# A change to a kernel

A Trainium2 kernel in raw Bass for eight cores. Each change is traced through the code before it is run; then its result is given, and at the end why.

## The inputs

The reference program's inputs, by name, type and shape, before any split over the cores:

~~~text
dense_ctx: float32 [1024, 16]
ids: int32 [1024, 32]
tbl_0: float32 [125000, 64]
tbl_1: float32 [1000, 64]
tbl_2: float32 [125000, 64]
tbl_3: float32 [12500, 64]
tbl_4: float32 [125000, 64]
tbl_5: float32 [12500, 64]
tbl_6: float32 [1250, 64]
tbl_7: float32 [1000, 64]
tbl_8: float32 [12500, 64]
tbl_9: float32 [1000, 64]
tbl_10: float32 [12500, 64]
tbl_11: float32 [1000, 64]
tbl_12: float32 [12500, 64]
tbl_13: float32 [1250, 64]
tbl_14: float32 [1250, 64]
tbl_15: float32 [12500, 64]
tbl_16: float32 [12500, 64]
tbl_17: float32 [1000, 64]
tbl_18: float32 [12500, 64]
tbl_19: float32 [1250, 64]
tbl_20: float32 [1250, 64]
tbl_21: float32 [1000, 64]
tbl_22: float32 [1250, 64]
tbl_23: float32 [1250, 64]
tbl_24: float32 [1250, 64]
tbl_25: float32 [1250, 64]
tbl_26: float32 [1000, 64]
tbl_27: float32 [1000, 64]
tbl_28: float32 [1000, 64]
tbl_29: float32 [1000, 64]
tbl_30: float32 [1000, 64]
tbl_31: float32 [1000, 64]
W_top1: float32 [512, 512]
b_top1: float32 [512]
W_top2: float32 [512, 256]
b_top2: float32 [256]
W_top3: float32 [256, 1]
L0_rec_W: float32 [496, 64, 64]
~~~

## The kernel

This version passes the check below.

~~~python
from contextlib import ExitStack
from typing import NamedTuple
import concourse.bass as bass
from concourse import mybir
FP32 = mybir.dt.float32
INT32 = mybir.dt.int32
ALU = mybir.AluOpType
ACT = mybir.ActivationFunctionType
AXIS = mybir.AxisListType
CORES = 8
BATCH, FIELDS, DIM, DENSE = 1024, 32, 64, 16
HID1, HID2 = 512, 256
PART = 128
ROWS = BATCH // CORES
PAIRS = FIELDS * (FIELDS - 1) // 2
FEATURES = PAIRS + DENSE
KT = FEATURES // PART
O1 = HID1 // PART
O2 = HID2 // PART
BANK = 512
BANK_PAIRS = BANK // DIM
BLOCKS = FIELDS // 2
assert ROWS == PART and FEATURES == KT * PART
COLUMN_PARTS = (0, 2)
PICK_PAIRS = ((30, 31), (28, 29), (26, 27), (17, 21))
LATE_TABLES, LATE_STEP = 2, 2
CHUNK, CHUNKS, SHIFT = 4, 250, 2
GROUPS = 2
HOLDERS = CHUNKS // GROUPS
SPLIT = 112
UNPAUSED, PAUSE = 3, 470
RING = 3
PROD_RING = 8
MOVED_BLOCK = 8
ROW_FULL = ((8, 0),)
ROW_ACT = 4
SUM_LAG = 1
Z_LAG = 4
QUADS, QUAD = 4, 32
TILE_PIECES = PART // 2
ADD_LAG = RING
W_FIRST, W_CHUNK = (6,), 8
EARLY_TURNS = 6
GATHER_BOUND = 9
FILL_BLOCKS = range(8, 11)
TURN_AHEAD = 1
COPY_AHEAD = 2
PICKS = [f for pair in PICK_PAIRS for f in pair]
PICKED = len(PICKS)
PICK_FIRST = min(PICKS)
SMALL = FIELDS - PICK_FIRST
GATHERED = [f for f in reversed(range(FIELDS)) if f not in PICKS]
def pair_row(i, j):
    return i * (2 * FIELDS - i - 1) // 2 + j - i - 1
class Step:
    def __init__(self, number, block, j, count, pieces, banks, fields, column):
        self.number, self.block, self.j, self.count, self.pieces = number, block, j, count, pieces
        self.banks, self.fields, self.column = banks, fields, column
        self.near = fields is not None
        self.act = 0 if column else min(ROW_ACT, count) if count == BANK_PAIRS and not self.near else count
        self.places = []
        self.base = None
    def pairs_of_bank(self, bank):
        if self.near:
            return [pair_row(f - 1, f) for f in self.fields]
        return [pair_row(2 * self.block + bank, self.j + k) for k in range(self.count)]
def near_step(number, block, blocks):
    fields = [2 * m + 1 for m in sorted(blocks)]
    return Step(number, block, None, len(fields), [(0, 0, f - 1, f, 1) for f in fields], 1, fields, False)
def by_columns(block, number, count):
    if count < BANK_PAIRS:
        return block in COLUMN_PARTS
    return (block, number) not in ROW_FULL
class Piece(NamedTuple):
    step: int
    bank: int
    n: int
    quad: int
    tile: int
    q: int
def plan():
    steps = []
    for m in reversed(range(BLOCKS)):
        if m == 0:
            steps.append(near_step(len(steps), 0, (0, 1)))
        for n, j in enumerate(range(2 * m + 2, FIELDS, BANK_PAIRS)):
            count = min(BANK_PAIRS, FIELDS - j)
            half = 1 if m == MOVED_BLOCK and n == 0 else 0
            steps.append(Step(len(steps), m, j, count, [(0, half, 2 * m, j, count), (1, 1, 2 * m + 1, j, count)], 2, None,
                              by_columns(m, n, count)))
        if m == MOVED_BLOCK:
            steps.append(near_step(len(steps), m, range(MOVED_BLOCK, BLOCKS)))
        if m == 2:
            steps.append(near_step(len(steps), m, range(2, MOVED_BLOCK)))
    halves, features = ([], []), []
    for step in steps:
        for bank, half, i, j, count in step.pieces:
            step.places.append(len(halves[half]))
            halves[half].extend(pair_row(i, j + k) for k in range(count))
        if not step.column:
            step.base = len(features)
            for bank in range(step.banks):
                features += step.pairs_of_bank(bank)
    assert len(halves[0]) == len(halves[1]) == PAIRS // 2
    assert sorted(halves[0] + halves[1]) == list(range(PAIRS))
    features += range(PAIRS, FEATURES)
    columns = [step.number for step in steps if step.column]
    groups = [tuple(columns[n:n + 2]) for n in range(0, len(columns), 2)]
    pieces, filled = [], [0, 0]
    for group in groups:
        first = 0 if filled[0] <= filled[1] else 1
        those = []
        for s, side in zip(group, (first, 1 - first)):
            for n in range(steps[s].count // 2):
                those += [Piece(s, bank, n, 2 * side + bank, *divmod(filled[side] + n, QUAD // 2)) for bank in range(2)]
            filled[side] += steps[s].count // 2
        pieces += sorted(those, key=lambda p: (p.tile, p.q, p.quad))
    assert len(pieces) % TILE_PIECES == 0 and filled[0] == filled[1] and len(features) % PART == 0
    assert all(a.tile <= b.tile for a, b in zip(pieces, pieces[1:]))
    return halves, steps, features, pieces, groups
HALVES, STEPS, FEATURES_OF_Z, PIECES, GROUPS_OF_TWO = plan()
HALF_PAIRS = PAIRS // 2
NSTEPS = len(STEPS)
ROW_STEPS = [s for s, step in enumerate(STEPS) if not step.column]
COLUMN_STEPS = [s for s, step in enumerate(STEPS) if step.column]
DVE_SUMS = [s for s in ROW_STEPS if STEPS[s].act < STEPS[s].count]
ZT = len(PIECES) // TILE_PIECES
LAST_PIECES = [PIECES[TILE_PIECES * (k + 1) - 1] for k in range(ZT)]
ADDED_GROUPS = [g for g in GROUPS_OF_TWO if not any(p.step in g for p in LAST_PIECES)]
ZK = len(FEATURES_OF_Z) // PART
assert ZT + ZK == KT
def w1_loads():
    loads = []
    for s, step in enumerate(STEPS):
        for bank in range(step.banks):
            rows = step.pairs_of_bank(bank)
            if step.column:
                p = next(p for p in PIECES if p.step == s and p.bank == bank)
                loads.append((ZK + p.tile, QUAD * p.quad + 2 * p.q, step.count, rows[0]))
                continue
            at = step.base + bank * step.count
            for k in range(step.count):
                tile, part = divmod(at + k, PART)
                if k and not step.near and part:
                    loads[-1] = loads[-1][:2] + (loads[-1][2] + 1, loads[-1][3])
                else:
                    loads.append((tile, part, 1, rows[k]))
    loads.append((ZK - 1, PART - DENSE, DENSE, PAIRS))
    assert sum(n for _, _, n, _ in loads) == FEATURES
    return loads
W1_LOADS = w1_loads()
def group_of(s):
    return next(g for g in GROUPS_OF_TWO if s in g)
def first_step(m):
    return next(s for s, step in enumerate(STEPS) if step.block == m)
def fill_columns(s):
    step = STEPS[s]
    if s == 0 or step.near and step.block == MOVED_BLOCK:
        return 384
    return 256 if step.block in FILL_BLOCKS and s == first_step(step.block) else 0
def last_step_of_z(k):
    return max(s for s in ROW_STEPS if STEPS[s].base < PART * (k + 1))
def w_loads():
    ends, at = [], 0
    for n in W_FIRST:
        at += n
        ends.append(at)
    while at < HALF_PAIRS:
        at = min(at + W_CHUNK, HALF_PAIRS)
        ends.append(at)
    return list(zip([0] + ends, ends))
W_LOADS = w_loads()
def load_of(place):
    return next(n for n, (first, end) in enumerate(W_LOADS) if first <= place < end)
def transposes():
    uses = [(0, "x", BLOCKS - 1)]
    for m in reversed(range(BLOCKS - 1)):
        at = first_step(m)
        uses.append((at if m >= BLOCKS - GATHER_BOUND else at - TURN_AHEAD, "x", m))
    uses += [(min(last_step_of_z(k) + Z_LAG, NSTEPS), "z", k) for k in range(ZK)]
    return sorted(uses, key=lambda u: u[0])
TRANSPOSES = transposes()
FIELD_USE = {m: u for u, (_, what, m) in enumerate(TRANSPOSES) if what == "x"}
TILE_USE = {k: u for u, (_, what, k) in enumerate(TRANSPOSES) if what == "z"}
def turn_bank(u):
    return u % 2 if u < EARLY_TURNS else 0
def freed_by(u):
    return max((v for v in range(u) if turn_bank(v) == turn_bank(u)), default=None)
def act_copies():
    copies = [(at, "turn", u) for u, (at, _, _) in enumerate(TRANSPOSES)]
    for k in range(ZT):
        copies.append((min(group_of(LAST_PIECES[k].step)[-1] + ADD_LAG + 1, NSTEPS + 1), "tile", k))
    return sorted(copies, key=lambda c: c[0])
COPIES = act_copies()
def build(nc, ids, dense, tables, W, W_top1, b_top1, W_top2, b_top2, W_top3, y):
    with ExitStack() as ctx:
        def sb(name, shape, dt=FP32):
            return ctx.enter_context(nc.sbuf_tensor(name, shape, dt))
        def ps(name, shape):
            return ctx.enter_context(nc.psum_tensor(name, shape, FP32))
        def sem(name):
            return ctx.enter_context(nc.semaphore(name))
        assert all(tables[f].shape[0] == CHUNK * CHUNKS for f in PICKS) and CHUNK == 4 == 1 << SHIFT
        ids_sb = sb("ids_sb", [PART, FIELDS], INT32)
        parts = sb("parts", [PART, 2, SMALL], INT32)
        parts_f = sb("parts_f", [PART, 2, SMALL])
        chunk_of = sb("chunk_of", [PART, GROUPS])
        place_of = sb("place_of", [PART, CHUNK])
        mask = sb("mask", [PART, SMALL, CHUNK])
        whole = sb("whole", [PART, PICKED, GROUPS, CHUNK * DIM])
        hot = sb("hot", [PART, PICKED, GROUPS, ROWS])
        rows = sb("rows", [PART, FIELDS, DIM])
        x_stat = sb("x_stat", [PART, BLOCKS, ROWS])
        x_moved = sb("x_moved", [PART, ROWS])
        w = sb("w", [PART, HALF_PAIRS * DIM])
        prod = sb("prod", [PART, PROD_RING, 2, BANK_PAIRS, DIM])
        z = sb("z", [PART, PART * ZK])
        zT = sb("zT", [PART, KT, ROWS])
        adder = sb("adder", [PART, 2 * QUAD - 2])
        h1T = sb("h1T", [PART, O1, ROWS])
        h2T = sb("h2T", [PART, O2, ROWS])
        w1 = sb("w1", [PART, KT, HID1])
        w2 = sb("w2", [PART, O1, HID2])
        w3 = sb("w3", [PART, O2])
        b1 = sb("b1", [PART, O1])
        b2 = sb("b2", [PART, O2])
        ident = sb("ident", [PART, PART])
        y_sb = sb("y_sb", [1, ROWS])
        pause = sb("pause", [PART, len(GATHERED) - UNPAUSED, PAUSE])
        left = ps("left", [PART, RING, 2, BANK_PAIRS, DIM])
        turned = ps("turned", [PART, 2, BANK // ROWS, ROWS])
        ends = left[:, :, :, :, :].rearrange("p r h n e -> p r h (n e)")[:, :, :, 0:ROWS]
        h1_acc = [ends[:, (NSTEPS + o // 2) % RING, o % 2, :] for o in range(O1)]
        h2_slot = (NSTEPS + 2) % RING
        h2_acc = ends[:, h2_slot, :, :]
        zt_acc = turned[:, 1, :, :]
        y_acc = turned[0:1, 0, 0, :]
        spread = [turned[:, 0, :, :], turned[:, 1, :, :]]
        spread += [left[:, r, 1, :, :].rearrange("p n e -> p (n e)").rearrange("p (n b) -> p n b", b=ROWS) for r in (2, 1)]
        spread = [bank[0:HOLDERS, 0:2, :] for bank in spread]
        found_banks = ((0, 0), (0, 1), (1, 0), (2, 0))
        found = [left[:, r, h, :, :].rearrange("p (f q) e -> p f q e", q=CHUNK) for r, h in found_banks]
        ids_in, ids_split, ids_cast = sem("ids_in"), sem("ids_split"), sem("ids_cast")
        chunk_numbers, place_numbers = sem("chunk_numbers"), sem("place_numbers")
        whole_in = [sem(f"whole_in{n}") for n in range(PICKED)]
        spread_ready, hot_made, mask_made = sem("spread_ready"), sem("hot_made"), sem("mask_made")
        found_ready, masked, halved_pick, picked = sem("found_ready"), sem("masked"), sem("halved_pick"), sem("picked")
        fields_in = [sem(f"fields_in{m}") for m in range(GATHERED[0] // 2 + 1)]
        w_in = [sem(f"w_in{n}") for n in range(len(W_LOADS))]
        w1_in, w2_in, w3_in = sem("w1_in"), sem("w2_in"), sem("w3_in")
        dense_in, b1_in, b2_in = sem("dense_in"), sem("b1_in"), sem("b2_in")
        ident_zeroed, ident_made = sem("ident_zeroed"), sem("ident_made")
        turned_ready, turned_copied = sem("turned_ready"), sem("turned_copied")
        left_ready, prod_ready = sem("left_ready"), sem("prod_ready")
        adder_zeroed, adder_made = sem("adder_zeroed"), sem("adder_made")
        added, tile_ready, tile_copied = sem("added"), sem("tile_ready"), sem("tile_copied")
        act_summed, dve_summed = sem("act_summed"), sem("dve_summed")
        h1_ready = [sem(f"h1_ready{o}") for o in range(O1)]
        h1_relu = [sem(f"h1_relu{o}") for o in range(O1)]
        h2_ready = sem("h2_ready")
        h2_relu = [sem(f"h2_relu{t}") for t in range(O2)]
        y_added, y_ready, y_out = sem("y_added"), sem("y_ready"), sem("y_out")
        def table(n):
            return tables[PICKS[n]].rearrange("(r g q) d -> r g (q d)", g=GROUPS, q=CHUNK)
        def row_steps(s):
            return sum(t <= s for t in ROW_STEPS)
        def wait_added(engine, s):
            t = max((t for t in COLUMN_STEPS if t <= s), default=None)
            group = next((g for g in GROUPS_OF_TWO if t in g), None)
            if group in ADDED_GROUPS:
                engine.wait_ge(added, ADDED_GROUPS.index(group) + 1)
            elif group is not None:
                engine.wait_ge(tile_ready, next(k for k, p in enumerate(LAST_PIECES) if p.step in group) + 1)
        def dve_sums(s):
            return sum(t <= s for t in DVE_SUMS)
        block = ctx.enter_context(nc.Block())
        @block.sync
        def _(sp):
            sp.dma_start(ids_sb[:, :], ids).then_inc(ids_in, 16)
            def load_tables(those):
                for n in those:
                    sp.dma_start(whole[0:SPLIT, n, :, :], table(n)[0:SPLIT, :, :]).then_inc(whole_in[n], 16)
            load_tables(range(PICKED - LATE_TABLES))
            for n, (first, end) in enumerate(W_LOADS):
                if n == 2:
                    load_tables(range(PICKED - LATE_TABLES, PICKED))
                cols = slice(DIM * first, DIM * end)
                sp.dma_start(w[:, cols], W[:, cols]).then_inc(w_in[n], 16)
            for tile, part, count, row in W1_LOADS:
                sp.dma_start(w1[part:part + count, tile, :], W_top1[row:row + count, :]).then_inc(w1_in, 16)
            sp.dma_start(w2[:, :, :], W_top2.rearrange("(k p) n -> p k n", p=PART)).then_inc(w2_in, 16)
            sp.wait_ge(y_ready, 1)
            sp.dma_start(y.rearrange("b a -> a b"), y_sb[:, :]).then_inc(y_out, 16)
            sp.wait_ge(y_out, 16)
        @block.gpsimd
        def _(pool):
            nc.gpsimd.memset(ident[:, :], 0.0).then_inc(ident_zeroed, 1)
            pool.wait_ge(ident_zeroed, 1)
            nc.gpsimd.affine_select(out=ident[:, :], in_=ident[:, :], compare_op=ALU.not_equal, fill=1.0,
                                    base=0, pattern=[[-1, PART]], channel_multiplier=1).then_inc(ident_made, 1)
            nc.gpsimd.iota(chunk_of[:, :], pattern=[[1, GROUPS]], base=0, channel_multiplier=GROUPS,
                           allow_small_or_imprecise_dtypes=True).then_inc(chunk_numbers, 1)
            nc.gpsimd.iota(place_of[:, :], pattern=[[1, CHUNK]], base=0, channel_multiplier=0,
                           allow_small_or_imprecise_dtypes=True).then_inc(place_numbers, 1)
            pool.wait_ge(ids_in, 16)
            for n, f in enumerate(GATHERED):
                if n >= UNPAUSED:
                    nc.gpsimd.memset(pause[:, n - UNPAUSED, :], 0.0)
                nc.gpsimd.indirect_dma_start(
                    rows[:, f, :], None, tables[f][:, :],
                    bass.IndirectOffsetOnAxis(ap=ids_sb[:, f:f + 1], axis=0),
                ).then_inc(fields_in[f // 2], 16)
        @block.tensor
        def _(pe):
            def free_bank(u):
                if freed_by(u) is not None:
                    pe.wait_ge(turned_copied, freed_by(u) + 1)
            def turn_fields(m, u):
                gathered = sum(f // 2 == m for f in GATHERED)
                if gathered:
                    pe.wait_ge(fields_in[m], 16 * gathered)
                for p, pair in enumerate(PICK_PAIRS):
                    if m in (pair[0] // 2, pair[1] // 2):
                        pe.wait_ge(picked, p + 1)
                free_bank(u)
                nc.tensor.transpose(turned[:, turn_bank(u), 0, :],
                                    rows[:, 2 * m:2 * m + 2, :].rearrange("p f d -> p (f d)"),
                                    ident[:, :]).then_inc(turned_ready, 1)
            def turn_tile(k, u):
                s = last_step_of_z(k)
                pe.wait_ge(act_summed, row_steps(s))
                if dve_sums(s):
                    pe.wait_ge(dve_summed, dve_sums(s))
                if k == ZK - 1:
                    pe.wait_ge(dense_in, 16)
                free_bank(u)
                nc.tensor.transpose(turned[:, turn_bank(u), 0, :], z[:, PART * k:PART * k + PART],
                                    ident[:, :]).then_inc(turned_ready, 1)
            def add_group(group):
                pe.wait_ge(prod_ready, group[-1] + 1)
                pe.wait_ge(adder_made, 2)
                those = [p for p in PIECES if p.step in group]
                for p in those:
                    if p.tile and p is PIECES[TILE_PIECES * p.tile]:
                        pe.wait_ge(tile_copied, p.tile)
                    last = nc.tensor.matmul(zt_acc[QUAD * p.quad:QUAD * p.quad + QUAD, p.tile, :],
                                            adder[:, QUAD - 2 - 2 * p.q:2 * QUAD - 2 - 2 * p.q],
                                            prod[:, p.step % PROD_RING, p.bank, 2 * p.n:2 * p.n + 2, :]
                                            .rearrange("p n b -> p (n b)"),
                                            start=(p.q == 0), stop=(p.q == QUAD // 2 - 1), skip_group_check=True)
                last.then_inc(added if group in ADDED_GROUPS else tile_ready, 1)
            def add_tile(k, outs):
                if k < ZK:
                    pe.wait_ge(turned_copied, TILE_USE[k] + 1)
                else:
                    pe.wait_ge(tile_copied, k - ZK + 1)
                for o in outs:
                    last = nc.tensor.matmul(h1_acc[o], w1[:, k, PART * o:PART * o + PART], zT[:, k, :],
                                            start=(k == 0), stop=(k == KT - 1))
                    if k == KT - 1:
                        last.then_inc(h1_ready[o], 1)
            def find_pair(p):
                for n in (2 * p, 2 * p + 1):
                    pe.wait_ge(hot_made, n // 2 + 1)
                    pe.wait_ge(whole_in[n], 32)
                    for g in range(GROUPS):
                        last = nc.tensor.matmul(found[n // 2][:, n % 2, :, :].rearrange("p q e -> p (q e)"),
                                                hot[0:HOLDERS, n, g, :], whole[0:HOLDERS, n, g, :],
                                                start=(g == 0), stop=(g == GROUPS - 1), skip_group_check=True)
                    last.then_inc(found_ready, 1)
            def fill(slot, columns):
                nc.tensor.matmul(left[:, slot, 0, :, :].rearrange("p n e -> p (n e)")[:, 0:columns], ident[:, :],
                                 ident[:, :].unsqueeze(1).broadcast_to([PART, columns // PART, PART]), start=True, stop=True)
            pe.wait_ge(ident_made, 1)
            fill(0, BANK)
            pe.wait_ge(ids_cast, 1)
            for n, f in enumerate(PICKS):
                nc.tensor.transpose(spread[n // 2][:, n % 2, :],
                                    parts_f[:, 0, f - PICK_FIRST:f - PICK_FIRST + 1].broadcast_to([PART, HOLDERS]),
                                    ident[:, :]).then_inc(spread_ready, 1)
            for p in range(len(PICK_PAIRS) - 1):
                find_pair(p)
            loads_seen = set()
            def await_w(place, count):
                for load in sorted({load_of(place), load_of(place + count - 1)} - loads_seen):
                    pe.wait_ge(w_in[load], 16)
                    loads_seen.add(load)
            for s, step in enumerate(STEPS):
                if s == LATE_STEP:
                    find_pair(len(PICK_PAIRS) - 1)
                if s >= RING:
                    pe.wait_ge(prod_ready, s - RING + 1)
                for u, (at, what, which) in enumerate(TRANSPOSES):
                    if at == s:
                        (turn_fields if what == "x" else turn_tile)(which, u)
                for group in GROUPS_OF_TWO:
                    if group[-1] == s - ADD_LAG:
                        add_group(group)
                if s < RING:
                    pe.wait_ge(masked, max(p + 1 for p, (r, _) in enumerate(found_banks) if r == s))
                if fill_columns(s):
                    fill(s % RING, fill_columns(s))
                if s == first_step(step.block):
                    pe.wait_ge(turned_copied, FIELD_USE[step.block] + 1)
                if step.column:
                    for n in range(step.count // 2):
                        for (bank, half, i, j, count), place in zip(step.pieces, step.places):
                            await_w(place + 2 * n, 2)
                            at = slice(DIM * half, DIM * half + DIM)
                            last = nc.tensor.matmul(left[:, s % RING, bank, 2 * n:2 * n + 2, :].rearrange("p n b -> p (n b)"),
                                                    w[at, DIM * (place + 2 * n):DIM * (place + 2 * n + 2)],
                                                    x_stat[at, i // 2, :], start=True, stop=True)
                else:
                    for n, ((bank, half, i, j, count), place) in enumerate(zip(step.pieces, step.places)):
                        await_w(place, count)
                        at = slice(DIM * half, DIM * half + DIM)
                        k = n if step.near else 0
                        x = x_stat[at, i // 2, :] if half == i % 2 else x_moved[at, :]
                        last = nc.tensor.matmul(left[:, s % RING, bank, k:k + count, :].rearrange("p n e -> p (n e)"),
                                                x, w[at, DIM * place:DIM * (place + count)], start=True, stop=True)
                last.then_inc(left_ready, 1)
            def add_rest(s):
                pe.wait_ge(prod_ready, s + 1)
                for group in GROUPS_OF_TWO:
                    if group[-1] == s:
                        add_group(group)
            add_rest(NSTEPS - 3)
            pe.wait_ge(w1_in, 16 * len(W1_LOADS))
            for u, (at, what, which) in enumerate(TRANSPOSES):
                if at == NSTEPS:
                    turn_tile(which, u)
            for k in range(KT - 1):
                add_tile(k, (0, 1))
            add_rest(NSTEPS - 2)
            for k in range(KT - 1):
                add_tile(k, (2, 3))
            add_rest(NSTEPS - 1)
            add_tile(KT - 1, range(O1))
            pe.wait_ge(w2_in, 16)
            for k in range(O1):
                pe.wait_ge(h1_relu[k], 1)
                for t in range(O2):
                    last = nc.tensor.matmul(h2_acc[:, t, :], w2[:, k, PART * t:PART * t + PART], h1T[:, k, :],
                                            start=(k == 0), stop=(k == O1 - 1))
                    if k == O1 - 1:
                        last.then_inc(h2_ready, 1)
            pe.wait_ge(w3_in, 16)
            pe.wait_ge(turned_copied, len(TRANSPOSES))
            for t in range(O2):
                pe.wait_ge(h2_relu[t], 1)
                last = nc.tensor.matmul(y_acc, w3[:, t:t + 1], h2T[:, t, :], start=(t == 0), stop=(t == O2 - 1))
            last.then_inc(y_added, 1)
        @block.vector
        def _(dve):
            def pick(p):
                f0, f1 = PICK_PAIRS[p]
                dve.wait_ge(found_ready, 2 * p + 2)
                terms = prod[:, PROD_RING - 1 - p, 0, :, :].rearrange("p (f q) e -> p f q e", q=CHUNK)
                places = mask[:, f0 - PICK_FIRST:f1 - PICK_FIRST + 1:f1 - f0, :]
                nc.vector.tensor_tensor(terms, found[p], places.unsqueeze(3).broadcast_to([PART, 2, CHUNK, DIM]),
                                        ALU.mult).then_inc(masked, 1)
                dve.wait_ge(masked, p + 1)
                nc.vector.tensor_tensor(terms[:, :, 0:2, :], terms[:, :, 0:2, :], terms[:, :, 2:4, :],
                                        ALU.add).then_inc(halved_pick, 1)
                dve.wait_ge(halved_pick, p + 1)
                nc.vector.tensor_tensor(rows[:, f0:f1 + 1:f1 - f0, :], terms[:, :, 0, :],
                                        terms[:, :, 1, :], ALU.add).then_inc(picked, 1)
            def multiply(s):
                step = STEPS[s]
                dve.wait_ge(left_ready, s + 1)
                if s >= PROD_RING:
                    if row_steps(s - PROD_RING):
                        dve.wait_ge(act_summed, row_steps(s - PROD_RING))
                    if dve_sums(s - PROD_RING):
                        dve.wait_ge(dve_summed, dve_sums(s - PROD_RING))
                    wait_added(dve, s - PROD_RING)
                out = prod[:, s % PROD_RING, 0:step.banks, 0:step.count, :]
                factor = left[:, s % RING, 0:step.banks, 0:step.count, :]
                if step.near:
                    fields = rows[:, step.fields[0]:step.fields[-1] + 1:2, :]
                    nc.vector.tensor_tensor(out[:, 0, :, :], factor[:, 0, :, :], fields, ALU.mult).then_inc(prod_ready, 1)
                    return
                if step.column:
                    fields = x_stat[:, step.j // 2:(step.j + step.count) // 2, :].rearrange("p m b -> p (m b)")
                else:
                    fields = rows[:, step.j:step.j + step.count, :].rearrange("p n e -> p (n e)")
                nc.vector.tensor_tensor(out.rearrange("p h n e -> p h (n e)"), factor.rearrange("p h n e -> p h (n e)"),
                                        fields.unsqueeze(1).broadcast_to([PART, 2, step.count * DIM]),
                                        ALU.mult).then_inc(prod_ready, 1)
            def sum_rest(s):
                step = STEPS[s]
                dve.wait_ge(prod_ready, s + 1)
                out = z[:, step.base:step.base + 2 * step.count].rearrange("p (h n) -> p h n", h=2)[:, :, step.act:step.count]
                terms = prod[:, s % PROD_RING, :, step.act:step.count, :]
                nc.vector.tensor_reduce(out, terms, AXIS.X, ALU.add).then_inc(dve_summed, 1)
            nc.vector.memset(adder[:, :], 0.0).then_inc(adder_zeroed, 1)
            dve.wait_ge(adder_zeroed, 1)
            for h in range(2):
                nc.vector.memset(adder[DIM * h:DIM * h + DIM, QUAD - 2 + h:QUAD - 1 + h], 1.0).then_inc(adder_made, 1)
            dve.wait_ge(ids_in, 16)
            small = ids_sb[:, PICK_FIRST:FIELDS]
            nc.vector.tensor_scalar(parts[:, 0, :], small, SHIFT, None, ALU.logical_shift_right).then_inc(ids_split, 1)
            nc.vector.tensor_scalar(parts[:, 1, :], small, CHUNK - 1, None, ALU.bitwise_and).then_inc(ids_split, 1)
            dve.wait_ge(ids_split, 2)
            nc.vector.tensor_copy(parts_f[:, :, :], parts[:, :, :]).then_inc(ids_cast, 1)
            dve.wait_ge(ids_cast, 1)
            dve.wait_ge(place_numbers, 1)
            nc.vector.tensor_tensor(mask[:, :, :], parts_f[:, 1, :].unsqueeze(2).broadcast_to([PART, SMALL, CHUNK]),
                                    place_of[:, :].unsqueeze(1).broadcast_to([PART, SMALL, CHUNK]),
                                    ALU.is_equal).then_inc(mask_made, 1)
            dve.wait_ge(chunk_numbers, 1)
            for p in range(PICKED // 2):
                dve.wait_ge(spread_ready, 2 * p + 2)
                nc.vector.tensor_tensor(hot[0:HOLDERS, 2 * p:2 * p + 2, :, :],
                                        spread[p].unsqueeze(2).broadcast_to([HOLDERS, 2, GROUPS, ROWS]),
                                        chunk_of[0:HOLDERS, :].unsqueeze(1).unsqueeze(3).broadcast_to([HOLDERS, 2, GROUPS, ROWS]),
                                        ALU.is_equal).then_inc(hot_made, 1)
            dve.wait_ge(mask_made, 1)
            for p in range(len(PICK_PAIRS) - 1):
                pick(p)
            summed = 0
            for s in range(NSTEPS):
                if s == LATE_STEP:
                    pick(len(PICK_PAIRS) - 1)
                multiply(s)
                while summed < len(DVE_SUMS) and DVE_SUMS[summed] <= s - SUM_LAG:
                    sum_rest(DVE_SUMS[summed])
                    summed += 1
            for s in DVE_SUMS[summed:]:
                sum_rest(s)
            dve.wait_ge(b1_in, 16)
            for o in range(1, O1, 2):
                dve.wait_ge(h1_ready[o], 1)
                nc.vector.tensor_scalar(h1T[:, o, :], h1_acc[o], b1[:, o:o + 1], 0.0, ALU.add, ALU.max).then_inc(h1_relu[o], 1)
            dve.wait_ge(h2_ready, 2)
            dve.wait_ge(b2_in, 16)
            nc.vector.tensor_scalar(h2T[:, 1, :], h2_acc[:, 1, :], b2[:, 1:2], 0.0, ALU.add, ALU.max).then_inc(h2_relu[1], 1)
            dve.wait_ge(y_added, 1)
            nc.vector.tensor_copy(y_sb[:, :], y_acc).then_inc(y_ready, 1)
        @block.scalar
        def _(act):
            for n in range(PICKED):
                act.dma_start(whole[SPLIT:HOLDERS, n, :, :], table(n)[SPLIT:HOLDERS, :, :]).then_inc(whole_in[n], 16)
            act.dma_start(b1[:, :], b_top1).then_inc(b1_in, 16)
            act.dma_start(z[:, PART * ZK - DENSE:PART * ZK], dense).then_inc(dense_in, 16)
            with nc.allow_non_contiguous_dma(reason="a bias and a column, 1 KB each"):
                act.dma_start(b2[:, :], b_top2.rearrange("(t p) -> p t", p=PART)).then_inc(b2_in, 16)
                act.dma_start(w3[:, :], W_top3.rearrange("(t p) a -> p (t a)", p=PART)).then_inc(w3_in, 16)
            def copy_turned(u):
                at, what, which = TRANSPOSES[u]
                act.wait_ge(turned_ready, u + 1)
                source = turned[:, turn_bank(u), 0, :]
                if what == "z":
                    nc.scalar.copy(zT[:, which, :], source).then_inc(turned_copied, 1)
                    return
                if which == MOVED_BLOCK:
                    nc.scalar.copy(x_moved[DIM:PART, :], source[0:DIM, :])
                nc.scalar.copy(x_stat[:, which, :], source).then_inc(turned_copied, 1)
            def copy_tile(k):
                act.wait_ge(tile_ready, k + 1)
                nc.scalar.copy(zT[:, ZK + k, :], zt_acc[:, k, :]).then_inc(tile_copied, 1)
            def copy(n):
                _, what, which = COPIES[n]
                (copy_turned if what == "turn" else copy_tile)(which)
            def sum_first(s):
                step = STEPS[s]
                act.wait_ge(prod_ready, s + 1)
                for bank in range(step.banks):
                    for k in range(step.act):
                        terms = prod[:, s % PROD_RING, bank, k, :]
                        col = step.base + bank * step.count + k
                        last = nc.scalar.activation(terms, terms, ACT.Copy, accum_out=z[:, col:col + 1])
                last.then_inc(act_summed, 1)
            done = 0
            for s in range(NSTEPS):
                while done < len(COPIES) and COPIES[done][0] <= s + COPY_AHEAD and COPIES[done][0] < NSTEPS:
                    copy(done)
                    done += 1
                if s in ROW_STEPS:
                    sum_first(s)
            for n in range(done, len(COPIES)):
                copy(n)
            act.wait_ge(b1_in, 16)
            for o in range(0, O1, 2):
                act.wait_ge(h1_ready[o], 1)
                nc.scalar.activation(h1T[:, o, :], h1_acc[o], ACT.Relu, bias=b1[:, o:o + 1]).then_inc(h1_relu[o], 1)
            act.wait_ge(b2_in, 16)
            act.wait_ge(h2_ready, 1)
            nc.scalar.activation(h2T[:, 0, :], h2_acc[:, 0, :], ACT.Relu, bias=b2[:, 0:1]).then_inc(h2_relu[0], 1)
def kernel(**inputs):
    import numpy as np
    import concourse.bacc as bacc
    from concourse.bass_utils import run_bass_kernel_spmd
    nc = bacc.Bacc("TRN2", target_bir_lowering=False, num_devices=CORES)
    W = np.asarray(inputs["L0_rec_W"])
    weights = {"W": np.ascontiguousarray(np.concatenate(
        [W[half].transpose(1, 0, 2).reshape(DIM, HALF_PAIRS * DIM) for half in HALVES]))}
    weights["b_top1"] = np.ascontiguousarray(np.asarray(inputs["b_top1"]).reshape(O1, PART).T)
    for name in [f"tbl_{f}" for f in range(FIELDS)] + ["W_top1", "W_top2", "b_top2", "W_top3"]:
        weights[name] = np.ascontiguousarray(inputs[name])
    batch = {name: np.asarray(inputs[name]) for name in ("ids", "dense_ctx")}
    in_maps = [{**{f"in_{n}": a for n, a in weights.items()},
                **{f"in_{n}": np.ascontiguousarray(a[ROWS * c:ROWS * (c + 1)]) for n, a in batch.items()}}
               for c in range(CORES)]
    ap = {name: nc.dram_tensor(name, a.shape, mybir.dt.from_np(a.dtype), kind="ExternalInput").ap()
          for name, a in in_maps[0].items()}
    y = nc.dram_tensor("out_y", (ROWS, 1), FP32, kind="ExternalOutput").ap()
    build(nc, ap["in_ids"], ap["in_dense_ctx"], [ap[f"in_tbl_{f}"] for f in range(FIELDS)], ap["in_W"],
          ap["in_W_top1"], ap["in_b_top1"], ap["in_W_top2"], ap["in_b_top2"], ap["in_W_top3"], y)
    r = run_bass_kernel_spmd(nc, in_maps, core_ids=list(range(CORES)))
    return np.concatenate([r.results[c]["out_y"] for c in range(CORES)])
~~~

## The check

Each version is built for the chip and then run in the instruction-level simulator with its race detector on. The run must end, and the outputs must be finite and agree with the reference within bounds. A version can fail by a data race, a semaphore race, a deadlock, NaN or inf, wrong values, a read of memory that it has not written, or a refusal by the build. The simulator fills memory that was never written with NaN and refuses most reads of bytes that still belong to an earlier tile.

## Change 1, to the kernel above

~~~diff
--- before.py
+++ after.py
@@ -21,7 +21,6 @@
 BANK_PAIRS = BANK // DIM
 BLOCKS = FIELDS // 2
 assert ROWS == PART and FEATURES == KT * PART
-COLUMN_PARTS = (0, 2)
 PICK_PAIRS = ((30, 31), (28, 29), (26, 27), (17, 21))
 LATE_TABLES, LATE_STEP = 2, 2
 CHUNK, CHUNKS, SHIFT = 4, 250, 2
@@ -32,24 +31,34 @@
 RING = 3
 PROD_RING = 8
 MOVED_BLOCK = 8
-ROW_FULL = ((8, 0),)
-ROW_ACT = 4
-SUM_LAG = 1
-Z_LAG = 4
+COLUMN_FULL = ((7, 0), (6, 0), (5, 0), (4, 0), (3, 0), (3, 2), (2, 1), (1, 1))
+FOLD_BLOCK = 3
+FOLD_WIDTHS = (DIM // 2, DIM // 4)
+SUM_LAG = {False: 1, True: 4}
+Z_LAG = 6
 QUADS, QUAD = 4, 32
 TILE_PIECES = PART // 2
+TILE = -1
 ADD_LAG = RING
 W_FIRST, W_CHUNK = (6,), 8
 EARLY_TURNS = 6
-GATHER_BOUND = 9
+GATHER_BOUND = 8
 FILL_BLOCKS = range(8, 11)
-TURN_AHEAD = 1
+TURN_AHEAD = 2
 COPY_AHEAD = 2
 PICKS = [f for pair in PICK_PAIRS for f in pair]
 PICKED = len(PICKS)
 PICK_FIRST = min(PICKS)
 SMALL = FIELDS - PICK_FIRST
 GATHERED = [f for f in reversed(range(FIELDS)) if f not in PICKS]
+def act_share(block, number):
+    if block >= 10:
+        return 1
+    if block >= MOVED_BLOCK:
+        return 3
+    if block > FOLD_BLOCK:
+        return 5
+    return 3 if block or number % 2 else 2
 def pair_row(i, j):
     return i * (2 * FIELDS - i - 1) // 2 + j - i - 1
 class Step:
@@ -57,20 +66,18 @@
         self.number, self.block, self.j, self.count, self.pieces = number, block, j, count, pieces
         self.banks, self.fields, self.column = banks, fields, column
         self.near = fields is not None
-        self.act = 0 if column else min(ROW_ACT, count) if count == BANK_PAIRS and not self.near else count
+        self.fold = not self.near and not column and block <= FOLD_BLOCK and not (block == 0 and j + 2 * BANK_PAIRS > FIELDS)
+        self.act = 0 if column else count if self.near else min(act_share(block, number), count if count > 2 else count // 2)
         self.places = []
-        self.base = None
     def pairs_of_bank(self, bank):
         if self.near:
             return [pair_row(f - 1, f) for f in self.fields]
         return [pair_row(2 * self.block + bank, self.j + k) for k in range(self.count)]
+    def column_of(self, bank, k):
+        return FEATURES_OF_Z.index(self.pairs_of_bank(bank)[k])
 def near_step(number, block, blocks):
     fields = [2 * m + 1 for m in sorted(blocks)]
     return Step(number, block, None, len(fields), [(0, 0, f - 1, f, 1) for f in fields], 1, fields, False)
-def by_columns(block, number, count):
-    if count < BANK_PAIRS:
-        return block in COLUMN_PARTS
-    return (block, number) not in ROW_FULL
 class Piece(NamedTuple):
     step: int
     bank: int
@@ -87,23 +94,20 @@
             count = min(BANK_PAIRS, FIELDS - j)
             half = 1 if m == MOVED_BLOCK and n == 0 else 0
             steps.append(Step(len(steps), m, j, count, [(0, half, 2 * m, j, count), (1, 1, 2 * m + 1, j, count)], 2, None,
-                              by_columns(m, n, count)))
+                              (m, n) in COLUMN_FULL))
         if m == MOVED_BLOCK:
             steps.append(near_step(len(steps), m, range(MOVED_BLOCK, BLOCKS)))
         if m == 2:
             steps.append(near_step(len(steps), m, range(2, MOVED_BLOCK)))
-    halves, features = ([], []), []
+    halves = ([], [])
     for step in steps:
         for bank, half, i, j, count in step.pieces:
             step.places.append(len(halves[half]))
             halves[half].extend(pair_row(i, j + k) for k in range(count))
-        if not step.column:
-            step.base = len(features)
-            for bank in range(step.banks):
-                features += step.pairs_of_bank(bank)
     assert len(halves[0]) == len(halves[1]) == PAIRS // 2
     assert sorted(halves[0] + halves[1]) == list(range(PAIRS))
-    features += range(PAIRS, FEATURES)
+    turned = {row for step in steps if step.column for bank in range(2) for row in step.pairs_of_bank(bank)}
+    features = [row for row in range(FEATURES) if row not in turned]
     columns = [step.number for step in steps if step.column]
     groups = [tuple(columns[n:n + 2]) for n in range(0, len(columns), 2)]
     pieces, filled = [], [0, 0]
@@ -123,6 +127,7 @@
 NSTEPS = len(STEPS)
 ROW_STEPS = [s for s, step in enumerate(STEPS) if not step.column]
 COLUMN_STEPS = [s for s, step in enumerate(STEPS) if step.column]
+FOLDS = [s for s in ROW_STEPS if STEPS[s].fold]
 DVE_SUMS = [s for s in ROW_STEPS if STEPS[s].act < STEPS[s].count]
 ZT = len(PIECES) // TILE_PIECES
 LAST_PIECES = [PIECES[TILE_PIECES * (k + 1) - 1] for k in range(ZT)]
@@ -130,23 +135,19 @@
 ZK = len(FEATURES_OF_Z) // PART
 assert ZT + ZK == KT
 def w1_loads():
-    loads = []
-    for s, step in enumerate(STEPS):
-        for bank in range(step.banks):
-            rows = step.pairs_of_bank(bank)
-            if step.column:
-                p = next(p for p in PIECES if p.step == s and p.bank == bank)
-                loads.append((ZK + p.tile, QUAD * p.quad + 2 * p.q, step.count, rows[0]))
-                continue
-            at = step.base + bank * step.count
-            for k in range(step.count):
-                tile, part = divmod(at + k, PART)
-                if k and not step.near and part:
-                    loads[-1] = loads[-1][:2] + (loads[-1][2] + 1, loads[-1][3])
-                else:
-                    loads.append((tile, part, 1, rows[k]))
-    loads.append((ZK - 1, PART - DENSE, DENSE, PAIRS))
-    assert sum(n for _, _, n, _ in loads) == FEATURES
+    loads, place = [], {}
+    for at, row in enumerate(FEATURES_OF_Z):
+        place[row] = divmod(at, PART)
+    for p in PIECES:
+        rows = STEPS[p.step].pairs_of_bank(p.bank)[2 * p.n:2 * p.n + 2]
+        for h, row in enumerate(rows):
+            place[row] = (ZK + p.tile, QUAD * p.quad + 2 * p.q + h)
+    for row in range(FEATURES):
+        tile, part = place[row]
+        if loads and loads[-1][:2] == (tile, part - loads[-1][2]):
+            loads[-1] = (tile, loads[-1][1], loads[-1][2] + 1, loads[-1][3])
+        else:
+            loads.append((tile, part, 1, row))
     return loads
 W1_LOADS = w1_loads()
 def group_of(s):
@@ -155,11 +156,14 @@
     return next(s for s, step in enumerate(STEPS) if step.block == m)
 def fill_columns(s):
     step = STEPS[s]
-    if s == 0 or step.near and step.block == MOVED_BLOCK:
+    if s == 0 or step.near:
         return 384
+    if step.count <= BANK_PAIRS // 2 and step.block <= FOLD_BLOCK:
+        return 256
     return 256 if step.block in FILL_BLOCKS and s == first_step(step.block) else 0
 def last_step_of_z(k):
-    return max(s for s in ROW_STEPS if STEPS[s].base < PART * (k + 1))
+    those = FEATURES_OF_Z[PART * k:PART * (k + 1)]
+    return max(s for s in ROW_STEPS for bank in range(STEPS[s].banks) if set(STEPS[s].pairs_of_bank(bank)) & set(those))
 def w_loads():
     ends, at = [], 0
     for n in W_FIRST:
@@ -177,15 +181,18 @@
     for m in reversed(range(BLOCKS - 1)):
         at = first_step(m)
         uses.append((at if m >= BLOCKS - GATHER_BOUND else at - TURN_AHEAD, "x", m))
-    uses += [(min(last_step_of_z(k) + Z_LAG, NSTEPS), "z", k) for k in range(ZK)]
+    uses += [(min(last_step_of_z(k) + Z_LAG, NSTEPS), "z", k) for k in range(1, ZK)]
+    uses.append((NSTEPS, "z", 0))
     return sorted(uses, key=lambda u: u[0])
 TRANSPOSES = transposes()
 FIELD_USE = {m: u for u, (_, what, m) in enumerate(TRANSPOSES) if what == "x"}
 TILE_USE = {k: u for u, (_, what, k) in enumerate(TRANSPOSES) if what == "z"}
+ADDED_AT = max(g[-1] for g in GROUPS_OF_TWO) + ADD_LAG
 def turn_bank(u):
-    return u % 2 if u < EARLY_TURNS else 0
+    return u % 2 if u < EARLY_TURNS or TRANSPOSES[u][0] > ADDED_AT else 0
 def freed_by(u):
-    return max((v for v in range(u) if turn_bank(v) == turn_bank(u)), default=None)
+    v = max((v for v in range(u) if turn_bank(v) == turn_bank(u)), default=None)
+    return TILE if turn_bank(u) and u >= EARLY_TURNS and v < EARLY_TURNS else v
 def act_copies():
     copies = [(at, "turn", u) for u, (at, _, _) in enumerate(TRANSPOSES)]
     for k in range(ZT):
@@ -234,7 +241,7 @@
         h2_slot = (NSTEPS + 2) % RING
         h2_acc = ends[:, h2_slot, :, :]
         zt_acc = turned[:, 1, :, :]
-        y_acc = turned[0:1, 0, 0, :]
+        y_acc = turned[0:1, 1 - turn_bank(TILE_USE[0]), 0, :]
         spread = [turned[:, 0, :, :], turned[:, 1, :, :]]
         spread += [left[:, r, 1, :, :].rearrange("p n e -> p (n e)").rearrange("p (n b) -> p n b", b=ROWS) for r in (2, 1)]
         spread = [bank[0:HOLDERS, 0:2, :] for bank in spread]
@@ -252,6 +259,7 @@
         ident_zeroed, ident_made = sem("ident_zeroed"), sem("ident_made")
         turned_ready, turned_copied = sem("turned_ready"), sem("turned_copied")
         left_ready, prod_ready = sem("left_ready"), sem("prod_ready")
+        halved, folded = sem("halved"), sem("folded")
         adder_zeroed, adder_made = sem("adder_zeroed"), sem("adder_made")
         added, tile_ready, tile_copied = sem("added"), sem("tile_ready"), sem("tile_copied")
         act_summed, dve_summed = sem("act_summed"), sem("dve_summed")
@@ -310,10 +318,21 @@
                     rows[:, f, :], None, tables[f][:, :],
                     bass.IndirectOffsetOnAxis(ap=ids_sb[:, f:f + 1], axis=0),
                 ).then_inc(fields_in[f // 2], 16)
+            for s in FOLDS:
+                pool.wait_ge(prod_ready, s + 1)
+                terms = prod[:, s % PROD_RING, :, STEPS[s].act:STEPS[s].count, :]
+                for n, width in enumerate(FOLD_WIDTHS):
+                    if n:
+                        pool.wait_ge(halved, FOLDS.index(s) + 1)
+                    fold = nc.gpsimd.tensor_tensor(terms[:, :, :, 0:width], terms[:, :, :, 0:width],
+                                                   terms[:, :, :, width:2 * width], ALU.add)
+                    fold.then_inc(folded if width == FOLD_WIDTHS[-1] else halved, 1)
         @block.tensor
         def _(pe):
             def free_bank(u):
-                if freed_by(u) is not None:
+                if freed_by(u) == TILE:
+                    pe.wait_ge(tile_copied, ZT)
+                elif freed_by(u) is not None:
                     pe.wait_ge(turned_copied, freed_by(u) + 1)
             def turn_fields(m, u):
                 gathered = sum(f // 2 == m for f in GATHERED)
@@ -356,8 +375,8 @@
                     pe.wait_ge(tile_copied, k - ZK + 1)
                 for o in outs:
                     last = nc.tensor.matmul(h1_acc[o], w1[:, k, PART * o:PART * o + PART], zT[:, k, :],
-                                            start=(k == 0), stop=(k == KT - 1))
-                    if k == KT - 1:
+                                            start=(k == ZK), stop=(k == 0))
+                    if k == 0:
                         last.then_inc(h1_ready[o], 1)
             def find_pair(p):
                 for n in (2 * p, 2 * p + 1):
@@ -419,23 +438,21 @@
                         last = nc.tensor.matmul(left[:, s % RING, bank, k:k + count, :].rearrange("p n e -> p (n e)"),
                                                 x, w[at, DIM * place:DIM * (place + count)], start=True, stop=True)
                 last.then_inc(left_ready, 1)
-            def add_rest(s):
-                pe.wait_ge(prod_ready, s + 1)
-                for group in GROUPS_OF_TWO:
-                    if group[-1] == s:
-                        add_group(group)
-            add_rest(NSTEPS - 3)
+            early = [ZK + k for k in range(ZT)] + list(reversed(range(1, ZK)))
+            pe.wait_ge(prod_ready, NSTEPS - RING + 1)
             pe.wait_ge(w1_in, 16 * len(W1_LOADS))
             for u, (at, what, which) in enumerate(TRANSPOSES):
-                if at == NSTEPS:
+                if at == NSTEPS and which:
                     turn_tile(which, u)
-            for k in range(KT - 1):
+            for k in early:
                 add_tile(k, (0, 1))
-            add_rest(NSTEPS - 2)
-            for k in range(KT - 1):
+            pe.wait_ge(prod_ready, NSTEPS - RING + 2)
+            for k in early:
                 add_tile(k, (2, 3))
-            add_rest(NSTEPS - 1)
-            add_tile(KT - 1, range(O1))
+            pe.wait_ge(prod_ready, NSTEPS)
+            fill(h2_slot, BANK)
+            turn_tile(0, TILE_USE[0])
+            add_tile(0, range(O1))
             pe.wait_ge(w2_in, 16)
             for k in range(O1):
                 pe.wait_ge(h1_relu[k], 1)
@@ -445,7 +462,8 @@
                     if k == O1 - 1:
                         last.then_inc(h2_ready, 1)
             pe.wait_ge(w3_in, 16)
-            pe.wait_ge(turned_copied, len(TRANSPOSES))
+            pe.wait_ge(turned_copied, TILE_USE[0])
+            pe.wait_ge(tile_copied, ZT)
             for t in range(O2):
                 pe.wait_ge(h2_relu[t], 1)
                 last = nc.tensor.matmul(y_acc, w3[:, t:t + 1], h2T[:, t, :], start=(t == 0), stop=(t == O2 - 1))
@@ -490,8 +508,11 @@
             def sum_rest(s):
                 step = STEPS[s]
                 dve.wait_ge(prod_ready, s + 1)
-                out = z[:, step.base:step.base + 2 * step.count].rearrange("p (h n) -> p h n", h=2)[:, :, step.act:step.count]
-                terms = prod[:, s % PROD_RING, :, step.act:step.count, :]
+                if step.fold:
+                    dve.wait_ge(folded, FOLDS.index(s) + 1)
+                first, second = step.column_of(0, step.act), step.column_of(1, step.act)
+                out = z[:, first:first + 2 * (second - first)].rearrange("p (h n) -> p h n", h=2)[:, :, 0:step.count - step.act]
+                terms = prod[:, s % PROD_RING, :, step.act:step.count, 0:FOLD_WIDTHS[-1] if step.fold else DIM]
                 nc.vector.tensor_reduce(out, terms, AXIS.X, ALU.add).then_inc(dve_summed, 1)
             nc.vector.memset(adder[:, :], 0.0).then_inc(adder_zeroed, 1)
             dve.wait_ge(adder_zeroed, 1)
@@ -523,7 +544,7 @@
                 if s == LATE_STEP:
                     pick(len(PICK_PAIRS) - 1)
                 multiply(s)
-                while summed < len(DVE_SUMS) and DVE_SUMS[summed] <= s - SUM_LAG:
+                while summed < len(DVE_SUMS) and DVE_SUMS[summed] <= s - SUM_LAG[STEPS[DVE_SUMS[summed]].fold]:
                     sum_rest(DVE_SUMS[summed])
                     summed += 1
             for s in DVE_SUMS[summed:]:
@@ -568,7 +589,7 @@
                 for bank in range(step.banks):
                     for k in range(step.act):
                         terms = prod[:, s % PROD_RING, bank, k, :]
-                        col = step.base + bank * step.count + k
+                        col = step.column_of(bank, k)
                         last = nc.scalar.activation(terms, terms, ACT.Copy, accum_out=z[:, col:col + 1])
                 last.then_inc(act_summed, 1)
             done = 0
~~~

### Trace

1. The diff, hunk by hunk.
- Constants: COLUMN_FULL replaces the row/column rules; FOLD_BLOCK, FOLD_WIDTHS, per-kind SUM_LAG, Z_LAG 6, GATHER_BOUND 8, TURN_AHEAD 2, `TILE = -1`, `act_share`.
- Step: `fold`, new `act`, `column_of` instead of `base`.
- plan: the columns of z follow natural row order with turned rows removed.
- FOLDS; `w1_loads` rebuilt from a place map.
- `fill_columns`, `last_step_of_z`: more fills; tile end found from feature sets.
- transposes, `turn_bank`, `freed_by`: z tile 0 last; late turns may use bank 1 of `turned`, guarded by `tile_copied`.
- `y_acc` moves to the other turned bank; semaphores `halved`, `folded`.
- gpsimd: fold adds in `prod`.
- tensor: `free_bank`, start/stop of `h1_acc`, new tail with a fill of `h2_slot`, changed waits before y.
- vector: `sum_rest` waits on `folded`, new z addressing; lag by kind.
- scalar: `column_of` for `accum_out`.

2. Step numbers. Blocks 14 to 11 give steps 0-3, block 10 gives 4-5, block 9 gives 6-7, block 8 gives 8-9 and near 10. Block 7 gives 11-12, block 6 13-15, block 5 16-18, block 4 19-21, block 3 22-24, block 2 25-28 and near 29, block 1 30-33, near 34, block 0 35-38. NSTEPS = 39. The column steps are 11, 13, 16, 19, 22, 24, 26, 31, each with 8 pieces, so 64 pieces, ZT = 1, ZK = 3, and KT = 4 holds. The groups are (11,13), (16,19), (22,24), (26,31); the first three are in ADDED_GROUPS and the last increments `tile_ready`.

3. z columns. Is the `sum_rest` window in bounds? Step 0 has act 1: `first` is (28,31) = 364 and `second` is (29,31) = 366, so the slice is 364:368 of 384. For step 1, `first` = (26,29) and `second` = (27,29) lie 4 apart, with 3 columns used per half. Each half is a run of one row with nothing turned in it. Dense occupies 368-383, which matches the DMA destination. In bounds.

4. w1 rows. `place` covers 384 features plus 64 pieces × 2 rows = 512. The merge test `loads[-1][:2] == (tile, part - loads[-1][2])` extends only consecutive partitions, and rows are visited in order. The adder window starts at 30 - 2q, so the output partition is 2q + h inside a quad, the same as `QUAD * p.quad + 2 * p.q + h`. Values agree.

5. Folds. FOLDS = 23, 25, 27, 28, 30, 32, 33, 35, 36, all with act < count. Pool adds in SBUF only, and the Trainium skill's GPSIMD page says Pool cannot touch PSUM; `prod` is SBUF. ACT writes k < act, Pool writes k ≥ act: disjoint. The second add waits on `halved` at index + 1, and `sum_rest` waits on `folded` at index + 1. Reuse of the slot by `multiply(s)` waits `dve_summed` for s - 8, which implies the fold ended. With lag 4, the sums due for s - 8 have already been issued before `multiply(s)`. Closed.

6. PSUM tail. h1_acc uses slot 0 for o = 0, 1 and slot 1 for o = 2, 3; the waits at 37 and 38 cover the DVE reads of steps 36 and 37. `fill(h2_slot, BANK)` writes slot 2 after `prod_ready` 39. The accumulation order is tiles 3, 2, 1, 0, with start at k == ZK = 3 and stop at 0. Consistent.

7. Transposes, by hand. x blocks 15 and 14 at step 0, then 13@1, 12@2, 11@3, 10@4, 9@6, 8@8, 7@9, 6@11, 5@14, 4@17, 3@20, 2@23, 1@28, 0@32. For z: kept features per row are 31, 30, 21, 20, 19, 18 for rows 0-5, cumulative 139, so tile 0 ends inside row 5. Tile 1 (128-255) holds row 5 from (5,13) through part of row 16, including (6,7) of near step 29; steps from 30 on touch only rows 0-3. So `last_step_of_z(1)` = 29 and its turn is at 35. Tile 2 ends with near step 10, so it turns at 16. Tile 0 is at 39. Sorted: u0-u10 are blocks 15 to 5, u11 is z2, u12-u16 are blocks 4 to 0, u17 is z1 at 35, u18 is z0.

8. Banks. ADDED_AT = 31 + 3 = 34. For u17, 35 > 34, so `turn_bank` = 17 % 2 = 1. The previous bank-1 use is u5, below EARLY_TURNS, so `freed_by(17)` returns TILE and the PE executes `pe.wait_ge(tile_copied, ZT)` = 1 before transpose 17. This protects `zt_acc`, which shares that bank, so data safety there closes. The remaining question is whether ACT can deliver that copy first.

9. ACT order. `act_copies` lists every "turn" entry first, then appends ("tile", 0) at min(31 + 3 + 1, 40) = 35. The sort is `key=lambda c: c[0]`, stable, so at the tie of 35 the entry (35, "turn", 17) stays ahead of (35, "tile", 0). In ACT's loop at s = 33, entries up to 35 are run: `copy(…)` first calls `copy_turned(17)`, which does `act.wait_ge(turned_ready, 18)`. Transposes u0-u16 supply only 17. The eighteenth increment is transpose 17 itself.

10. Closing the cycle. At s = 35 the PE first satisfies prod_ready 33, having issued the last group at s = 34. It then meets turn_tile(1, 17): act_summed for step 29 is already done, dve_summed for step 29 follows without ACT's later work, and then comes `tile_copied` ≥ 1. The only increment of `tile_copied` is in `copy_tile`, on ACT, placed after `copy_turned(17)`. ACT waits for the PE's transpose, and the PE waits for ACT's tile copy. ScalarE's queue is strict FIFO by the Trainium skill's PSUM page, so the later copy cannot pass. Could another line increment `turned_ready`? Only the two transposes in `turn_fields` and `turn_tile` do, each once per u. No escape.

11. Earlier hazards, briefly. z2's copy is taken by ACT at s = 14 while PE at step 16 needs sums only up to 10: no cycle. x turns two steps ahead need ACT copies that are issued at s = at - 2, and PE reaching at = 9 needs only DVE products up to step 6: fine. The first group at s = 16 writes bank 1 after the PE has seen turned_copied 8, past u5. `y_acc` in bank 1 waits turned_copied 18, covering u17; it is never reached.

12. Forecast. No race or refusal was found ahead of step 35. The circular wait between `tile_copied` and `turned_ready` does not depend on timing, so it is met on every schedule: the run should hang with ACT at step 33 and the PE at step 35.

Verdict before the run: it deadlocks (chance of passing: 3 in 100).

### Result

The version deadlocked.

~~~text
DeadlockException: Deadlock detected!
simulate(): machine quiescent with 32 timeline(s) still parked — deadlock:
  core 0 I-1225: parked on SemWait { wait: SyncWait { sync_type: semaphore, id: 173, ant_name: Some("turned_ready"), wait_mode: sem_ge_imm, wait_value: Some(18), wait_reg: None }, receive_overhead_ns: 8 }
  core 0 I-129: parked on SemWait { wait: SyncWait { sync_type: semaphore, id: 198, ant_name: Some("y_ready"), wait_mode: sem_ge_imm, wait_value: Some(1), wait_reg: None }, receive_overhead_ns: 0 }
  core 0 I-263: parked on SemWait { wait: SyncWait { sync_type: semaphore, id: 176, ant_name: Some("prod_ready"), wait_mode: sem_ge_imm, wait_value: Some(36), wait_reg: None }, receive_overhead_ns: 35 }
[cut]
~~~

## Trying a fix

Steps 9 and 10 found it: I-1225 parked on `turned_ready` 18 is `copy_turned(17)`, ahead of `copy_tile(0)`. A repair must put the tile copy first at the tie of 35; the `tile_copied` guard must stay, since transpose 17 overwrites `zt_acc`'s bank.

~~~diff
--- before.py
+++ after.py
@@ -198,5 +198,5 @@
     for k in range(ZT):
         copies.append((min(group_of(LAST_PIECES[k].step)[-1] + ADD_LAG + 1, NSTEPS + 1), "tile", k))
-    return sorted(copies, key=lambda c: c[0])
+    return sorted(copies, key=lambda c: (c[0], c[1] == "turn"))
 COPIES = act_copies()
 def build(nc, ids, dense, tables, W, W_top1, b_top1, W_top2, b_top2, W_top3, y):
~~~

At s = 33 ScalarE now waits first for `tile_ready`, which the PE increments at step 34 after `prod_ready` 32; neither needs ScalarE's sum of step 33. The copy then admits transpose 17, whose sums reach only step 29. Turn copies keep their order, so the `turned_copied` counts hold. The risk lies in the unrun tail: `y_acc` in bank 1, `fill(h2_slot, BANK)` and the last folds. Their waits were recounted and appear closed. Chance of passing: 91 in 100.

The patched version passed the check.

The run confirms that, once `copy_tile(0)` precedes `copy_turned(17)`, the folds and the tail pass the check; it was not run on a chip. The patch cures the fault and adds no wait, as transpose 17 waits for that copy anyway. The code shows no other such tie. "A repair must put the tile copy first at the tie of 35" is too narrow: a tile key of 34 would also place it first.

## Why change 1 failed

The deciding rule is code order on in-order queues: an engine that waits for a count cannot reach the later instruction on which the other engine depends. The Trainium skill's PSUM page calls ScalarE's queue strict FIFO. Before the change `turn_bank` gave 0 to every use from `EARLY_TURNS` on, so no transpose's bank guard asked for `tile_copied`, and the order at a tie closed no such cycle. A chip would hang too (not run).

The trace in hindsight. The forecast was right. Step 9 decided it, with the stable tie at 35, and step 10 closed the cycle. The parked `prod_ready` 36 agrees with step 12's tensor stop at step 35, because step 34's product is the last one made. The patched version differs only in the sort key of `act_copies`, so the simulator also accepted the z columns, the W1 placement, the folds and the tail that steps 3 to 6 closed, and the `y_acc` wait of step 11, which is now reached. That says nothing about a chip.

To carry over. When a change makes one engine wait for a copy before an instruction, and the copying engine works from a sorted in-order list, check that the copy stands ahead of any entry waiting on that instruction. Python's sort is stable, so entries with equal keys stay in insertion order.
